# A change to a kernel

A Trainium2 kernel in raw Bass. Each change is traced through the code before it is run; then its result is given, and at the end why.

## The inputs

The reference program's inputs, by name, type and shape:

~~~text
x: float32 [6250, 512]
src: int32 [100000]
dst: int32 [100000]
L0_gnn_W1: float32 [512, 256]
L0_gnn_b1: float32 [256]
L0_gnn_W2: float32 [256, 512]
L0_gnn_b2: float32 [512]
L0_mix_kqv_w: float32 [512, 1536]
L0_mix_kqv_b: float32 [1536]
L0_mix_proj_w: float32 [512, 512]
L0_mix_proj_b: float32 [512]
L0_mix_n1_g: float32 [512]
L0_mix_n1_b: float32 [512]
L0_mix_n2_g: float32 [512]
L0_mix_n2_b: float32 [512]
L0_mix_mlp_w1: float32 [512, 512]
L0_mix_mlp_b1: float32 [512]
L0_mix_mlp_w2: float32 [512, 512]
L0_mix_mlp_b2: float32 [512]
L0_mix_w: float32 [256, 512]
L0_ffn_fc1_w: float32 [256, 512]
L0_ffn_fc1_b: float32 [256]
L0_ffn_fc2_w: float32 [256, 256]
L0_ffn_fc2_b: float32 [256]
~~~

## The kernel

This version passes the check below. Parts that the changes do not touch are left out, as marked.

~~~python
from contextlib import ExitStack
import numpy as np
import concourse.bass as bass
from concourse import mybir
F32, F32R, F16, BF16, I32 = (mybir.dt.float32, mybir.dt.float32r, mybir.dt.float16, mybir.dt.bfloat16,
                              mybir.dt.int32)
ALU, ACT = mybir.AluOpType, mybir.ActivationFunctionType
N, D, E = 6250, 512, 100000
P, NT = 125, 50
STEPS = NT // 2
HID, M, HL = 256, 256, 256
KC, KH = D // 128, HID // 128
RW = HID + 1
EDGE_ROWS, EDGE_COLS = P, E // P
COLS = 1024
PAIRS = E // 256 + NT
BP = 4
BATCHES = PAIRS // BP
RING = 3 * BP
# ... lines 20 to 45 left out
def pair_counts():
# ... lines 47 to 54 left out
    done = lambda v: start + sum(third[:v])
    assert done(len(third)) == PAIRS
    assert all(done(lag + u - 1) >= PAIRS - NT + 2 * u + 2 for u in range(STEPS))
    return turn, second, between, third, lag
def spread(count, parts):
# ... lines 60 to 71 stand in the diff
        self.j, self.s = u // 2, u % 2
        self.g = u + STEPS * max(0, phase - 1)
        self.n = self.g
        self.b, self.loads = self.n % 2, self.n // 2
def each_step(phase):
    return [Step(phase, u) for u in range(STEPS)]
def build_program(nc, d):
    ctx = ExitStack()
    with ctx:
# ... lines 81 to 85 left out
        def sem(name):
            counters.append(new_sem(name))
            return counters[-1]
# ... lines 89 to 92 left out
        ACC = sb("acc", NT * RW)
        STEP_WORDS, CONST_WORDS = 12736, 6600
        EDGE_WORDS, LATE_WORDS, ATT_WORDS = 2560, 2 * KC * (D + HID + M), 2 * KC * (2 * D + M)
        with ExitStack() as shared:
            WEIGHTS, STEP, CONST = (shared.enter_context(nc.sbuf_tensor("sb_" + name, [128, words], F32)) for name, words in (
# ... lines 98 to 102 left out
        XH, XL = sb("x_high", XT_WORDS), sb("x_low", XT_WORDS)
# ... lines 104 to 125 left out
        acc = ACC[:, :].rearrange("p (t f) -> p t f", f=RW)
# ... lines 127 to 151 left out
        gnn2_w, fc1e, fc2_w, hT3 = late(KH, D), late(2, HL), late(2, HL), late(2, KC, 2 * P)
# ... lines 153 to 161 left out
        ident = const(128)
        pmat = const(KH, D)
        b1_bc, bv_bc, bvp_bc, mb2_bc, b2_bc, fb2_bc = (
# ... lines 165 to 171 left out
        kqb, m1b, f1b, mean_w = const(2 * KC), const(KC), const(2), const(128)
# ... lines 173 to 177 left out
        stat6 = const(2, 6)
# ... lines 179 to 182 left out
        mvs, tiny, quiet, pool_tiny = const(2, 2), const(1), const(2), const(2)
        s1_ = carver(STEP)
        s1_(2, KC, 2 * P)
        xt = s1_(2, KC, 2 * P)
        xh, xl = (v[:, :].rearrange("p (s c r) -> p s c r", s=2, c=KC) for v in (XH, XL))
# ... lines 188 to 202 left out
        s3_ = carver(STEP)
        x3, y3, h3, gT3 = s3_(2, 2, D), s3_(2, 2, D), s3_(2, D), s3_(KC, 2 * P)
        z3 = x3
        z4 = [s3_(2, D) for _ in range(3)] + [v[:, s] for v in (x3, y3) for s in (0, 1)]
        z_of = lambda t: z4[SLOT[t.u]]
        accT, t4, xn4 = s3_(KH, 2 * P), s3_(D), s3_(D)
        ll, llT, gT4, dlt, quarter = s3_(HL), s3_(2, P), s3_(2, P), s3_(HL), s3_(HL)
        ve, rs, up, nm4, mv4 = s3_(2, 2), s3_(2, 2), s3_(2, 2), s3_(2, 2), s3_(2, 2, 2)
        nms = s3_(2)
        interp, fc1_t = (z4[h].rearrange("p a (b c) -> p (a b) c", c=HL) for h in (0, 1))
        bank = [ctx.enter_context(nc.psum_tensor(f"bank{i}", [128, 512], F32)) for i in range(6)]
# ... lines 214 to 219 stand in the diff
        table = nc.dram_tensor("hidden_rows", [N, HID], F32).ap()
        y_d = nc.dram_tensor("y_rows", [N, D], F32).ap()
        z_d = nc.dram_tensor("z_rows", [N, D], F32).ap()
# ... lines 223 to 225 left out
        all_engines = sem("phase_end")
        pair = lambda name: [sem(name + "0"), sem(name + "1")]
        e_in, c_in, proj_in, late_in, rows_in = (sem(n) for n in (
            "edges_in", "sort_consts_in", "proj_in", "late_in", "late_rows_in"))
        gnn_in, r_in, w_in, w2_in, v_in, iota_in = (new_sem(n) for n in (
            "r_weights_in", "norm_weights_in", "k_weights_in", "q_weights_in", "v_weights_in", "slot_numbers_in"))
# ... lines 232 to 238 stand in the diff
        split, k_mm, w_mm, w_ok, sq, ex, nx, v_mm, kpn_ok = (sem(n) for n in (
            "x_split", "kq_products", "kqw_products", "kqw_rows", "kq_squared", "exps",
            "square_sums", "v_products", "kp_scaled"))
        (h_rows, tr, h_t, feat, feat_c, r_up, r_ok, kadd, hk_mm, qn, qt, qtc,
         y_mm, y_read, zadd, z_ok, m_mm, hits, g_mm, g_add, x_high) = (sem(n) for n in (
# ... lines 244 to 246 left out
        r_high, r_low = sem("r_high_halves"), sem("r_low_halves")
        a_tr, a_t, a_mm = sem("acc_transposed"), sem("accT"), sem("w2_products")
        y_ok = pair("y_rows")
        with_b2, x1_ok, var_ok, rs_ok, llr, ll_tr, ll_t, f1, gl, f2, dl, xu, o_ok = (sem(n) for n in (
# ... lines 251 to 255 left out
        ev_fc = sem("fc_in")
        dve_self, pool_self = sem("dve_self"), sem("pool_self")
        dve_own = [sem(f"dve_own{i}") for i in range(4)]
# ... lines 259 to 268 left out
        def _(sp):
            def load_rows(t):
                sp.dma_start(x_in[0:P, t.b], x_d[:, t.u * 2:t.u * 2 + 2, :]).then_inc(x_ld[t.b], 16)
            def load_xt(t):
                sp.dma_start(xt[:, t.b].rearrange("p a b -> p (a b)"),
                             d["x_t"][:, t.u * (KC * 2 * P):(t.u + 1) * (KC * 2 * P)]).then_inc(xt_ld[t.b], 16)
# ... lines 275 to 284 left out
            for t, s in ((ident, "ident"), (iota_p, "iota_p"), (after_tile, "after_tile"), (part4, "part4")):
# ... lines 286 to 295 left out
            for t in each_step(1):
                sp.wait_ge(w_mm, t.g * 2 + 3)
# ... lines 298 to 305 left out
            for t in each_step(2):
                if t.u + 2 < STEPS:
                    sp.wait_ge(v_mm, t.u + 2)
                    load_xt(passes[t.n + 2])
                store_y(t)
            sp.wait_ge(v_mm, STEPS + 1)
# ... lines 312 to 321 left out
            def load_z(u):
                k = SLOT[u]
                if USE[u] > 0:
                    sp.wait_ge(o_st[k], 16 * USE[u] + 1)
                elif k < 3:
                    sp.wait_ge(ev("pe_fc1"), 1)
                else:
                    sp.wait_ge(zadd, STEPS + 1)
                    sp.wait_ge(h_rows, STEPS + 1)
                    z_stored(steps[STEPS - 2])
                    z_stored(steps[STEPS - 1])
                z_stored(steps[u])
                sp.dma_start(z4[k][0:P], rows(z_d)[:, u * 2:u * 2 + 2, :]).then_inc(z_ld[k], 16)
            def store_z(t):
                sp.wait_ge(z_ok, t.u + 2)
# ... lines 337 to 339 left out
            def late_io(v):
                a, b = v, v - LAG
                if 0 < a <= STEPS:
# ... lines 343 to 349 stand in the diff
                    load_xd(steps[a + 1].j, steps[a + 1].s)
                if a + 2 < STEPS:
                    sp.wait_ge(zadd, a + 2)
# ... lines 353 to 362 stand in the diff
                load_xd(0, s)
                load_yd(0, s)
            for t, s in ((mb2_bc, "L0_mix_mlp_b2"), (b2_bc, "L0_gnn_b2")):
# ... lines 366 to 370 left out
            for k in range(7):
                sp.wait_ge(o_st[k], 16 * SLOT.count(k) + 1)
        @block.gpsimd
        def _(pool):
            blank = float(np.array((KEY_BASE + BLANK_TILE) << (SRC_BITS + 7) | 127 << DST_BITS, np.int32).view(np.float32))
            def loads(done, pairs):
# ... lines 377 to 382 left out
            for odd, value in ((0, blank), (1, -blank)):
                pool.memset(keys[0].rearrange("p (h c) -> p h c", c=2)[:, :, odd], value).then_inc(ev("blanks"), 1)
# ... lines 385 to 391 left out
            def pool_seq(inst):
                pool_n[0] += 1
                inst.then_inc(pool_self, 1)
# ... lines 395 to 406 left out
            def low_halves(t):
                pool.wait_ge(r_high, t.u + 2)
                high, low = parted_h[t.b][0:P, :, 0:HID], parted_h[t.b][0:P, :, HID:2 * HID]
                pool.tensor_tensor(low, acc[0:P, t.u * 2:t.u * 2 + 2, 0:HID], high, ALU.subtract).then_inc(r_low, 1)
# ... lines 411 to 422 left out
            def gathers(end):
                for n in range(issued[0], min(end, PAIRS)):
                    if n == 0:
                        pool.wait_ge(w_mm, STEPS * 2 + 1)
                    if n >= RING:
                        pool.wait_ge(g_mm, n - RING + 2)
                    for h in (0, 1):
                        pool.indirect_dma_start(
                            out=ring[:, n % RING * 2 + h, 0:HID], out_offset=None, in_=table,
                            in_offset=bass.IndirectOffsetOnAxis(ap=row_of[:, n, h:h + 1], axis=0)
                            ).then_inc(gathered[n % RING], 16)
                issued[0] = max(issued[0], min(end, PAIRS))
# ... lines 435 to 462 stand in the diff
            pe.wait_ge(ev("consts"), 1)
            def mean(bk, raw, n):
# ... lines 465 to 472 left out
            mean(BA, gnn1_raw, HID).then_inc(made("gnn1_mean")[0], 1)
# ... lines 474 to 517 left out
            bias_row(BC, v_raw).then_inc(made("v_raw")[0], 1)
            means("q", q_raw, folded_q, vb_q, wt, (BG, BH[:, 0:M], BH[:, M:2 * M]))
            pe.wait_ge(*made("v_gained"))
            mean(BC, v_raw, D).then_inc(made("v_mean")[0], 1)
# ... lines 522 to 527 left out
            def k_products(t, m):
                if m == 0:
                    pe.wait_ge(split, t.n + 2)
                pe.wait_ge(sq, t.g * 2 + 1)
                product((BA, BE)[m][0:P, :], t, m, w1_parts, WK, D).then_inc(k_mm, 1)
                pe.wait_ge(w_ok, t.g * 2 + 1)
                pe.wait_ge(r_up, t.u * 2 + 1)
                product((BB, BF)[m][0:P, :], t, m, w1_parts, WR, HID + M).then_inc(w_mm, 1)
# ... lines 536 to 543 left out
            def sort_part(u):
# ... lines 545 to 549 left out
                elif u == SORTED + 2:
                    pe.wait_ge(ev("past"), 1)
                    pe.matmul(BH[:, 0:PAIRS], ones_h[0:NT, :], past[0:NT, :], start=True, stop=True).then_inc(ev("pe_tiles"), 1)
# ... lines 553 to 560 left out
            def phase1(t, last):
# ... lines 562 to 569 left out
                pe.wait_ge(x_ld[t.b], t.loads * 16 + 17)
# ... lines 571 to 598 left out
            def groups(count):
                for n in range(group_at[0], group_at[0] + count):
                    if n % BP == 0:
                        pe.wait_ge(hits, n // BP + 2)
                    pe.wait_ge(gathered[n % RING], 32 * (n // RING + 1))
                    if n >= 2:
                        pe.wait_ge(g_add, n)
                    for h in (0, 1):
                        bk, one_hot, row = (BE, BH)[n % 2], hit[n // BP % 2][:, n % BP * 2 + h, :], ring_h[:, n % RING * 2 + h]
                        if h == 0:
                            pe.matmul(bk[0:P, 0:RW], one_hot, row[:, LOW_AND_ONE], start=True, stop=False)
                        mm = pe.matmul(bk[0:P, 0:HID], one_hot, row[:, HIGH], start=False, stop=False)
                        if h == 1:
                            mm = pe.matmul(bk[0:P, 0:RW], one_hot, row[:, LOW_AND_ONE], start=False, stop=True)
                    mm.then_inc(g_mm, 1)
                group_at[0] += count
            def phase2(t, last):
                banks, counts = (BC, BD), spread(SECOND[t.u], 8)
                for m in (0, 1):
# ... lines 618 to 625 left out
                    if m == 1:
                        mm.then_inc(v_mm, 1)
# ... lines 628 to 680 left out
            pe.wait_ge(g_add, group_at[0] + 1)
# ... lines 682 to 689 left out
            def transposes(t):
                pe.wait_ge(h_rows, t.g + 2)
                pe.wait_ge(h_t, t.g * 2 + 1)
                for bk, cs in ((BF, (0, 1)), (BG, (2, 3))):
                    for i, c in enumerate(cs):
                        for m in (0, 1):
                            last = pe.transpose(bk[:, i * 250 + m * P:i * 250 + m * P + P],
                                                h3[0:P, m, c * 128:(c + 1) * 128], ident[0:P, 0:P])
                    last.then_inc(tr, 1)
            def features(t, i):
                bk = (BA, BB)[i]
                pe.wait_ge(h_t, t.g * 2 + 3)
                pe.wait_ge(feat_c, t.g * 2 + i + 1)
                if i == 1:
                    pe.wait_ge(dl, max(1, t.u - LAG + 1))
                for c in (2 * i, 2 * i + 1):
                    for k in range(KC):
                        last = pe.matmul(bk[:, (c % 2) * 250:(c % 2) * 250 + 2 * P],
                                         mlp1_w[:, k, c * 128:(c + 1) * 128], hT3[:, t.s, k, :],
                                         start=k == 0, stop=k == KC - 1)
                last.then_inc(feat, 1)
            def mlp2(t, i):
                pe.wait_ge(feat_c, t.u * 2 + i + 2)
                for m in (0, 1):
                    for k in (2 * i, 2 * i + 1):
                        mm = pe.matmul((BC, BD)[m][0:P, :], gT3[:, k, m * P:(m + 1) * P], mlp2_w[:, k, :],
                                       start=k == 0, stop=k == KC - 1)
                if i == 1:
                    mm.then_inc(m_mm, 1)
            def tail_weights():
                pe.wait_ge(ev_fc, 33)
                for i in range(2):
                    for k in range(i, i + 3):
                        mm = pe.matmul(BC[:, i * HL:(i + 1) * HL], interp[:, k, i * 128:(i + 1) * 128], fc1_t[:, k, :],
                                       start=k == i, stop=k == i + 2)
# ... lines 725 to 736 stand in the diff
                pe.wait_ge(a_t, t.u + 2)
                for m in (0, 1):
# ... lines 739 to 744 stand in the diff
                pe.wait_ge(z_ok, min(STEPS, t.u + LAG) + 1)
                for c in (0, 1):
                    mm = pe.transpose(BC[:, c * P:(c + 1) * P], ll[0:P, c * 128:(c + 1) * 128], ident[0:P, 0:P])
                mm.then_inc(ll_tr, 1)
            def fc1(t):
                pe.wait_ge(ll_t, t.u + 2)
# ... lines 751 to 762 stand in the diff
            steps = each_step(0)
            transposes(steps[0])
# ... lines 765 to 804 stand in the diff
            act.wait_ge(ev("consts"), 1)
            def stats(t):
                act.wait_ge(x_ld[t.b], t.loads * 16 + 17)
                act.wait_ge(st_sq, t.u + 1)
                for i in (0, 1):
                    act.activation(stat_junk[0:P, i], x_in[0:P, t.b, i], ACT.Copy,
                                   accum_out=sum_x[0:P, bass.ds(t.u * 2 + i, 1)]).then_inc(st_sum, 1)
                act.wait_ge(st_sum, t.u * 2 + 3)
                act.activation(nmean[0:P, bass.ds(t.u * 2, 2)], sum_x[0:P, bass.ds(t.u * 2, 2)], ACT.Copy,
                               scale=-1.0 / D).then_inc(st_mean, 1)
# ... lines 815 to 819 left out
            def copy_hT(t, dst):
                for i, bk in ((0, BF), (1, BG)):
                    act.wait_ge(tr, t.g * 2 + i + 2)
                    act.copy(dst[:, t.s, 2 * i:2 * i + 2, :].rearrange("p a b -> p (a b)"), bk[:, 0:500]).then_inc(h_t, 1)
            def exps(t, banks, used):
# ... lines 825 to 829 left out
                act.activation(nxd[0:P, :], hsq[0:P, :], ACT.Copy, scale=-0.5).then_inc(nx, 1)
                act.wait_ge(nx, t.g + 2)
                used(t)
                for m in (0, 1):
                    act.wait_ge(w_ok, t.g * 2 + m + 2)
                    act.activation(kp[0:P, m], kw[0:P, m], ACT.Exp, bias=nxd[0:P, m:m + 1]).then_inc(ex, 1)
            def next_step(t):
                return Step(t.phase, t.u + 1)
            def high_parts(t, used, value):
                act.wait_ge(xt_ld[t.b], t.loads * 16 + 17)
                act.wait_ge(used, value + 1)
                act.copy(xh[:, t.b].bitcast(F32R), xt[:, t.b]).then_inc(x_high, 1)
# ... lines 842 to 844 left out
            for t in each_step(1):
# ... lines 846 to 848 left out
                exps(t, (BA, BE), lambda t: act.wait_ge(kadd, t.u + 1))
# ... lines 850 to 855 left out
                act.activation(acc[0:P, t.u * 2:t.u * 2 + 2, 0:HID], rt[0:P], ACT.Relu).then_inc(r_ok, 1)
                act.wait_ge(r_st[t.b], 16 * (t.u // 2) + 1)
                act.activation(parted_h[t.b][0:P, :, 0:HID], rt[0:P], ACT.Relu).then_inc(r_high, 1)
                if 0 < t.u < STEPS - 1:
                    stats(next_step(t))
                if t.u == SORTED + 5:
                    act.wait_ge(ev("rows_listed"), 1)
                    for raw, off, n in ((v_raw, WV, D), (q_raw, WQ, D), (folded_q, WQW, M)):
                        mm = act.copy(w2_parts[:, 0, :, off:off + n].bitcast(F32R), raw)
                    mm.then_inc(ev("qv_high"), 1)
            def phase2(t, last):
                exps(t, (BA, BG), lambda t: act.wait_ge(qn, t.u + 1))
# ... lines 868 to 873 stand in the diff
            act.activation(tmp_a[0:P, :], mv[0:P, :, 1], ACT.Sqrt, bias=eps_c[0:P, 1:2]).then_inc(ev("a_s3"), 1)
            act.wait_ge(ev("v_s3"), 1)
            def norm_rows(t):
                act.wait_ge(y_ld[t.s], t.j * 16 + 17)
                act.wait_ge(tr, t.g * 2 + 1)
                for m in (0, 1):
                    last = act.activation(h3[0:P, m], y3[0:P, t.s, m], ACT.Identity,
                                          scale=s12[0:P, t.u * 2 + m:t.u * 2 + m + 1], bias=nm12[0:P, t.u * 2 + m:t.u * 2 + m + 1])
                last.then_inc(h_rows, 1)
            def gelus(t, i):
                act.wait_ge(feat, t.g * 2 + i + 2)
                for c in (2 * i, 2 * i + 1):
                    mm = act.activation(gT3[:, c, :], (BA, BB)[i][:, (c % 2) * 250:(c % 2) * 250 + 250], ACT.Gelu,
                                        bias=m1b[:, c:c + 1])
                mm.then_inc(feat_c, 1)
# ... lines 889 to 895 stand in the diff
                act.copy(llT.rearrange("p a b -> p (a b)"), BC[:, 0:2 * P]).then_inc(ll_t, 1)
            def tail_gelus(t):
# ... lines 898 to 917 stand in the diff
            norm_rows(steps[0])
            copy_hT(steps[0], hT3)
            for v in range(LAST):
                a, b = v, v - LAG
# ... lines 922 to 927 left out
                    gelus(steps[a], 0)
                if 0 <= b < STEPS:
# ... lines 930 to 947 stand in the diff
            n_self = [0]
            def seq(inst):
                n_self[0] += 1
                inst.then_inc(dve_self, 1)
                dve.wait_ge(dve_self, n_self[0] + 1)
# ... lines 953 to 974 left out
            def sort_op(inst):
                sort_n[0] += 1
                inst.then_inc(sort_ok, 1)
# ... lines 978 to 1031 left out
            def low_parts(t):
                dve.wait_ge(x_high, t.n + 2)
                dve.tensor_tensor(xl[:, t.b].bitcast(F32R), xt[:, t.b], xh[:, t.b], ALU.subtract).then_inc(split, 1)
# ... lines 1035 to 1106 left out
            class Chain:
                def __init__(self, s, per):
                    self.sem, self.per = s, per
                def start(self, t):
                    self.t, self.n = t, 0
                def __call__(self, inst):
                    self.n += 1
                    inst.then_inc(self.sem, 1)
                def wait(self):
# ... lines 1116 to 1138 stand in the diff
                    last_keys = sorted_keys.bitcast(I32).rearrange("p (q c) -> p q c", c=256)[:, :, 255]
                    ts(last_bits, last_keys, SRC_BITS + 7, ALU.logical_shift_right)
                    ts(last_tile, last_bits, float(KEY_BASE), ALU.subtract)
                    dve.tensor_tensor(within, last_tile.unsqueeze(2).to_broadcast([128, 4, NT]),
                                      iota_p[:, 0:NT].unsqueeze(1).to_broadcast([128, 4, NT]), ALU.is_le
# ... lines 1144 to 1149 left out
                elif u == SORTED + 1:
# ... lines 1151 to 1153 left out
                    dve.tensor_scalar(past[0:NT, :], iota_g[0:NT, :], end_g[0:NT, 0:1], None, ALU.is_ge).then_inc(ev("past"), 1)
# ... lines 1155 to 1177 left out
            for t in each_step(1):
# ... lines 1179 to 1185 left out
                for m in (0, 1):
                    kqw_rows(t, m, (BB, BF)[m][0:P, HID:HID + M], bkw_bc, m + 1)
                    dve.wait_ge(r_high, t.u + 1)
                    dve.scalar_tensor_tensor(out=rt[0:P, m], in0=(BB, BF)[m][0:P, 0:HID], scalar=s1[0:P, t.u * 2 + m:t.u * 2 + m + 1],
                                             in1=b1_bc[0:P, :], op0=ALU.mult, op1=ALU.add).then_inc(r_up, 1)
# ... lines 1191 to 1193 left out
                dve.tensor_tensor(kps[0:P], kps[0:P], kp[0:P], ALU.add).then_inc(kadd, 1)
# ... lines 1195 to 1203 left out
            def add_groups(count):
                for n in range(added[0], added[0] + count):
                    if n % BP == 0:
                        _, here = nc.values_load_multi_w_load_instructions(
                            pair_off[0:1, n:n + BP], engines=[mybir.EngineType.DVE], min_val=0, max_val=(NT - 1) * RW,
                            skip_runtime_bounds_check_because="the offsets are clamped where they are written")
                        offs.update(zip(range(n, n + BP), here))
                    dve.wait_ge(g_mm, n + 2)
                    if n > 0:
                        dve.wait_ge(g_add, n + 1)
                    dst = ACC[0:P, bass.ds(offs[n], RW)]
                    dve.tensor_tensor(dst, dst, (BE, BH)[n % 2][0:P, 0:RW], ALU.add).then_inc(g_add, 1)
                    if n % BP == BP - 1 and n // BP + 2 < BATCHES:
                        one_hots(n // BP + 2)
                added[0] += count
            dve.wait_ge(w_mm, STEPS * 2 + 1)
# ... lines 1220 to 1228 left out
            add_groups(TURN // 2)
            dve.wait_ge(ev("qv_high"), 1)
            for raw, off, n in ((v_raw, WV, D), (q_raw, WQ, D), (folded_q, WQW, M)):
                mm = dve.tensor_tensor(w2_parts[:, 1, :, off:off + n].bitcast(F32R), raw, w2_parts[:, 0, :, off:off + n],
                                       ALU.subtract)
# ... lines 1234 to 1240 stand in the diff
                own.wait()
                own(dve.tensor_scalar(tiny[0:1, 0:1], stat6[0:1, 0, 0:1], 1.0, None, ALU.mult))
                for m in (0, 1):
# ... lines 1244 to 1250 stand in the diff
            dve.wait_ge(ev("pe_kptv"), 1)
            for i, bk in ((0, BC), (1, BD)):
                dve.tensor_copy(kptv[:, 2 * i:2 * i + 2, :].rearrange("p a b -> p (a b)"), bk[:, :])
            dve.drain().then_inc(ev("kptv"), 1)
            q_rows(Step(2, 0))
# ... lines 1256 to 1260 left out
            def phase2(t, more, last):
                counts = spread(SECOND[t.u], 8)
# ... lines 1263 to 1267 left out
                own2.wait()
                own2(dve.tensor_scalar(den[0:P, :], den[0:P, :], 256.0 * EPS_ATTN, None, ALU.add))
                own2.wait()
                own2(dve.reciprocal(rden[0:P, :], den[0:P, :]))
                own2.wait()
                own2(dve.tensor_tensor(rden[0:P, :], rden[0:P, :], sinv12[0:P, bass.ds(t.u * 2, 2)], ALU.mult))
                own2.wait()
                dve.wait_ge(qt, t.u + 1)
                for m in (0, 1):
                    mm = dve.tensor_scalar(kpn[0:P, m], kp[0:P, m], rden[0:P, m:m + 1], None, ALU.mult)
                mm.then_inc(qn, 1)
# ... lines 1279 to 1287 stand in the diff
                dve.wait_ge(y_st[t.s], t.j * 16 + 1)
                for m, bk in enumerate((BC, BD)):
                    dve.wait_ge(y_mm, t.u * 2 + m + 2)
                    dve.scalar_tensor_tensor(out=y_out[0:P, t.s, m], in0=bk[0:P, :], scalar=s12[0:P, bass.ds(t.u * 2 + m, 1)],
                                             in1=bvp_bc[0:P, :], op0=ALU.mult, op1=ALU.add).then_inc(y_read, 1)
                    add_groups(counts[6 + m])
                dve.wait_ge(y_read, t.u * 2 + 3)
                row_stats(y_out[0:P, t.s], t, own2).then_inc(y_ok[t.s], 1)
# ... lines 1296 to 1312 left out
            own3, own4 = Chain(dve_own[2], 1), Chain(dve_own[3], 8)
            dve.wait_ge(rows_in, 7 * 16 + 1)
            seq(dve.tensor_scalar(fb2_bc[:, :], fb2_bc[:, :], 0.5, None, ALU.mult))
            def skip_rows(t):
# ... lines 1317 to 1319 left out
                dve.tensor_tensor(z3[0:P, t.s], x3[0:P, t.s], y3[0:P, t.s], ALU.add).then_inc(zadd, 1)
# ... lines 1321 to 1323 left out
            def z_rows(t):
                own3.wait()
                dve.wait_ge(m_mm, t.u + 2)
                for m, bk in ((0, BC), (1, BD)):
                    mm = dve.tensor_tensor(z3[0:P, t.s, m], z3[0:P, t.s, m], bk[0:P, :], ALU.add)
                mm.then_inc(z_ok, 1)
            def add_b2(t):
                dve.wait_ge(z_ld[SLOT[t.u]], 16 * USE[t.u] + 17)
                dve.wait_ge(g_add, PAIRS - NT + 2 * t.u + 2 + 1)
                z = z_of(t)
                for m in (0, 1):
                    mm = dve.scalar_tensor_tensor(out=z[0:P, m], in0=b2_bc[0:P, :], scalar=acc[0:P, t.u * 2 + m, HID:RW],
                                                  in1=z[0:P, m], op0=ALU.mult, op1=ALU.add)
                mm.then_inc(with_b2, 1)
# ... lines 1338 to 1354 stand in the diff
                    mm = dve.bn_aggr(mv4[0:P, t.s, m, :], stat6[0:P, m, :])
                own4(mm)
                own4.wait()
                dve.tensor_scalar(ve[0:P, t.s], mv4[0:P, t.s, :, 1], EPS1, None, ALU.add).then_inc(var_ok, 1)
            def ll_rows(t):
                z = z_of(t)
# ... lines 1361 to 1371 stand in the diff
                dve.wait_ge(ll_tr, t.u + 1)
                dve.scalar_tensor_tensor(out=ll[0:P], in0=cols[:, :, 0], scalar=nms[0:P, t.s:t.s + 1], in1=cols[:, :, 1],
                                         op0=ALU.add, op1=ALU.add).then_inc(llr, 1)
                dve.wait_ge(llr, t.u + 2)
                own4(dve.scalar_tensor_tensor(out=quarter[0:P], in0=ll[0:P], scalar=-0.25, in1=fb2_bc[0:P, :],
                                              op0=ALU.mult, op1=ALU.add))
# ... lines 1378 to 1389 stand in the diff
                    o = z_of(t)[0:P, m].rearrange("p (c m) -> p c m", m=2)
                    mm = dve.tensor_tensor(o, o, dlt[0:P].unsqueeze(2).to_broadcast([P, HL, 2]), ALU.add)
                mm.then_inc(o_ok, 1)
            steps = each_step(0)
# ... lines 1394 to 1414 stand in the diff
    "L0_mix_proj_b": (D,), "L0_mix_n1_g": (D,), "L0_mix_n1_b": (D,), "L0_mix_n2_g": (D,), "L0_mix_n2_b": (D,),
    "L0_mix_mlp_w1": (D, D), "L0_mix_mlp_b1": (D,), "L0_mix_mlp_w2": (D, D), "L0_mix_mlp_b2": (D,),
    "L0_ffn_fc1_b": (HL,), "L0_ffn_fc2_b": (HL,),
# ... lines 1418 to 1453 left out
~~~

## The check

Each version is built for the chip and then run in the instruction-level simulator with its race detector on. The run must end, and the outputs must be finite and agree with the reference within bounds. A version can fail by a data race, a semaphore race, a deadlock, NaN or inf, wrong values, a read of memory that it has not written, or a refusal by the build. The simulator fills memory that was never written with NaN and refuses most reads of bytes that still belong to an earlier tile.

## Change 1, to the kernel above

~~~diff
--- before.py
+++ after.py
@@ -60,12 +60,11 @@
     return [count * (i + 1) // parts - count * i // parts for i in range(parts)]
 TURN, SECOND, BETWEEN, THIRD, LAG = pair_counts()
 LAST = STEPS + LAG
-MORE_SLOTS = STEPS + 5 - LAG
+MORE_SLOTS = STEPS + 3 - LAG
 SLOT = [u % 3 if u < MORE_SLOTS else (3 + u - MORE_SLOTS) % 7 for u in range(STEPS)]
 USE = [SLOT[:u].count(SLOT[u]) for u in range(STEPS)]
-GATHERED = next(v for v in range(LAST) if TURN + sum(SECOND) + BETWEEN + sum(THIRD[:v]) + RING >= PAIRS)
-BY_POOL = GATHERED + 2 - LAG
-assert MORE_SLOTS >= 4 and BY_POOL > MORE_SLOTS
+IN_BANKS = STEPS - LAG + 1
+assert MORE_SLOTS >= 4 and IN_BANKS >= 1
 class Step:
     def __init__(self, phase, u):
         self.phase, self.u = phase, u
@@ -214,6 +213,14 @@
         BA, BB, BC, BD, BE, BF = bank
         turn_bank = ctx.enter_context(nc.psum_tensor("turn_bank", [128, COLS], F32))
         BG, BH = turn_bank[:, 0:512], turn_bank[:, 512:1024]
+        def x1_of(t, m):
+            if t.u < IN_BANKS:
+                return z_of(t)[0:P, m]
+            return ((BF, BG), (BA, BD))[t.u % 2][m][0:P, :]
+        def sums_bank(t):
+            return BF if t.u <= IN_BANKS else BB
+        def fc1_out(t):
+            return BD if t.u + LAG < STEPS else BC[:, 2 * P:4 * P]
         def rows(t):
             return t.rearrange("(p t) f -> p t f", t=NT)
         x_d, out_d = rows(d["x"]), rows(d["out"])
@@ -232,7 +239,7 @@
         x_ld, xt_ld, x3_ld, y_ld = (pair(n) for n in ("x_in", "xT_in", "x3_in", "y_in"))
         r_st, y_st, z_st = (pair(n) for n in ("r_stored", "y_stored", "z_stored"))
         z_ld, o_st = ([sem(f"{n}{k}") for k in range(7)] for n in ("z_in", "out_stored"))
-        pool_b2, pool_o, b2_rows = sem("z_with_b2_by_pool"), sem("out_rows_by_pool"), sem("b2_rows")
+        up_ok = sem("x1_up")
         gathered = [new_sem(f"gathered{k}") for k in range(RING)]
         st_sum, st_mean, st_sq, scaled = (sem(n) for n in ("stat_sums", "stat_means", "stat_squares", "row_scales"))
         sort_ok, sort_tr = sem("sort_exchanges"), sem("keys_transposed")
@@ -343,7 +350,10 @@
                     store_z(steps[a - 1])
                 if 0 <= b + 2 < MORE_SLOTS:
                     load_z(b + 2)
-                if MORE_SLOTS <= b + 4 < STEPS:
+                if v == STEPS:
+                    for u in range(MORE_SLOTS, b + 5):
+                        load_z(u)
+                elif v > STEPS and b + 4 < STEPS:
                     load_z(b + 4)
                 if 0 < a and a + 1 < STEPS:
                     z_stored(steps[a - 1])
@@ -353,10 +363,7 @@
                     sp.wait_ge(h_rows, a + 2)
                     load_yd(steps[a + 2].j, steps[a + 2].s)
                 if 0 <= b < STEPS:
-                    if b < BY_POOL:
-                        sp.wait_ge(o_ok, b + 2)
-                    else:
-                        sp.wait_ge(pool_o, b - BY_POOL + 2)
+                    sp.wait_ge(o_ok, b + 2)
                     sp.dma_start(out_d[:, b * 2:b * 2 + 2, :], z4[SLOT[b]][0:P]).then_inc(o_st[SLOT[b]], 16)
             steps = each_step(0)
             for s in (0, 1):
@@ -435,28 +442,12 @@
             def roots(t):
                 pool.wait_ge(var_ok, t.u + 2)
                 pool.tensor_tensor(rs[0:P, t.s], ve[0:P, t.s], neg_half[0:P, :], ALU.pow).then_inc(rs_ok, 1)
-            def out_rows(t):
-                pool.wait_ge(dl, t.u + 2)
-                pool.wait_ge(xu, t.u + 2)
-                for m in (0, 1):
-                    o = z_of(t)[0:P, m].rearrange("p (c m) -> p c m", m=2)
-                    mm = pool.tensor_tensor(o, o, dlt[0:P].unsqueeze(2).to_broadcast([P, HL, 2]), ALU.add)
-                mm.then_inc(pool_o, 1)
-            def add_b2(t):
-                pool.wait_ge(z_ld[SLOT[t.u]], 16 * USE[t.u] + 17)
-                pool.wait_ge(b2_rows, t.u - BY_POOL + 2)
-                z = z_of(t)[0:P]
-                pool.tensor_tensor(z, z, h3[0:P], ALU.add).then_inc(pool_b2, 1)
             steps = each_step(0)
             for v in range(LAST):
                 gathers(TURN + sum(SECOND) + BETWEEN + sum(THIRD[:v]) + RING)
                 b = v - LAG
                 if 0 <= b + 1 < STEPS:
                     roots(steps[b + 1])
-                if BY_POOL <= b < STEPS:
-                    out_rows(steps[b])
-                if BY_POOL <= b + 2 < STEPS:
-                    add_b2(steps[b + 2])
         @block.tensor
         def _(pe):
             pe.wait_ge(ev("counters_set"), 1)
@@ -725,12 +716,15 @@
                 mm.then_inc(ev("pe_fc1"), 1)
                 pe.wait_ge(ev("a_fc1"), 1)
             def acc_transposes(t):
-                pe.wait_ge(h_t, min(2 * STEPS, (t.u + LAG) * 2) + 1)
-                pe.wait_ge(x1_ok, t.u + 1)
+                if t.u <= IN_BANKS:
+                    pe.wait_ge(h_t, min(2 * STEPS, (t.u + LAG) * 2) + 1)
+                    pe.wait_ge(x1_ok, t.u + 1)
+                else:
+                    pe.wait_ge(dl, t.u - 1)
                 pe.wait_ge(g_add, PAIRS - NT + 2 * t.u + 2 + 1)
                 for c in range(KH):
                     for m in (0, 1):
-                        mm = pe.transpose(BF[:, c * 250 + m * P:c * 250 + (m + 1) * P],
+                        mm = pe.transpose(sums_bank(t)[:, c * 250 + m * P:c * 250 + (m + 1) * P],
                                           acc[0:P, t.u * 2 + m, c * 128:(c + 1) * 128], ident[0:P, 0:P])
                 mm.then_inc(a_tr, 1)
             def w2_products(t):
@@ -739,6 +733,24 @@
                     for c in range(KH):
                         mm = pe.matmul((BF, BG)[m][0:P, :], accT[:, c, m * P:(m + 1) * P], gnn2_w[:, c, :],
                                        start=c == 0, stop=c == KH - 1)
+                mm.then_inc(a_mm, 1)
+            def x1_opened(t, m):
+                pe.wait_ge(with_b2, t.u + 2)
+                if t.u >= IN_BANKS + 2:
+                    pe.wait_ge(xu, t.u)
+                    pe.wait_ge(llr, t.u)
+                else:
+                    pe.wait_ge(h_t, 2 * STEPS + 1)
+                    pe.wait_ge(x1_ok, IN_BANKS + 1)
+                    pe.wait_ge(feat_c, 2 * STEPS + 1)
+                    pe.wait_ge(z_ok, STEPS + 1)
+                pe.matmul(x1_of(t, m), ident[0:P, 0:P], z_of(t)[0:P, m], start=True, stop=False)
+            def x1_products(t):
+                pe.wait_ge(a_t, t.u + 2)
+                for m in (0, 1):
+                    for c in range(KH):
+                        mm = pe.matmul(x1_of(t, m), accT[:, c, m * P:(m + 1) * P], gnn2_w[:, c, :],
+                                       start=False, stop=c == KH - 1)
                 mm.then_inc(a_mm, 1)
             def ll_transposes(t):
                 pe.wait_ge(llr, t.u + 2)
@@ -751,12 +763,14 @@
                 pe.wait_ge(gl, t.u + 1)
                 for h in (0, 1):
                     for i in (0, 1):
-                        mm = pe.matmul(BD[:, h * P:(h + 1) * P], fc1e[:, i, h * 128:(h + 1) * 128], llT[:, i, :],
+                        mm = pe.matmul(fc1_out(t)[:, h * P:(h + 1) * P], fc1e[:, i, h * 128:(h + 1) * 128], llT[:, i, :],
                                        start=i == 0, stop=i == 1)
                 mm.then_inc(f1, 1)
             def fc2(t):
                 pe.wait_ge(gl, t.u + 2)
                 pe.wait_ge(dl, t.u + 1)
+                if t.u + LAG >= STEPS:
+                    pe.wait_ge(a_t, min(STEPS, t.u + 3) + 1)
                 for c in (0, 1):
                     mm = pe.matmul(BB[0:P, 0:HL], gT4[:, c, :], fc2_w[:, c, :], start=c == 0, stop=c == 1)
                 mm.then_inc(f2, 1)
@@ -765,40 +779,55 @@
             for v in range(LAST):
                 a, b = v, v - LAG
                 counts = spread(THIRD[v], 4)
-                if 0 <= b + 1 < STEPS and a < STEPS:
-                    acc_transposes(steps[b + 1])
                 if a < STEPS:
+                    if 0 <= b + 1:
+                        acc_transposes(steps[b + 1])
                     features(steps[a], 0)
                     groups(counts[0])
-                if 0 <= b + 1 < STEPS:
-                    w2_products(steps[b + 1])
-                if a >= STEPS:
-                    groups(counts[0] + counts[1])
-                if 0 <= b < STEPS:
-                    ll_transposes(steps[b])
-                if a < STEPS:
+                    if 0 <= b + 1:
+                        w2_products(steps[b + 1])
+                    if 0 <= b:
+                        ll_transposes(steps[b])
                     features(steps[a], 1)
-                if 0 <= b < STEPS:
-                    fc1(steps[b])
-                if a < STEPS:
+                    if 0 <= b:
+                        fc1(steps[b])
                     groups(counts[1])
                     pe.wait_ge(z_ok, a + 1)
                     if a == 2:
                         tail_weights()
-                    if b >= 0:
+                    if 0 <= b:
                         pe.wait_ge(gl, b + 2)
                     mlp2(steps[a], 0)
-                groups(counts[2])
-                if 0 <= b < STEPS:
+                    groups(counts[2])
+                    if 0 <= b:
+                        fc2(steps[b])
+                    mlp2(steps[a], 1)
+                    if a + 1 < STEPS:
+                        pe.wait_ge(x1_ok, max(0, b + 2) + 1)
+                        transposes(steps[a + 1])
+                    groups(counts[3])
+                    if a + 1 == STEPS:
+                        acc_transposes(steps[b + 2])
+                else:
+                    more = b + 2 < STEPS
+                    if a == STEPS:
+                        for m in (0, 1):
+                            x1_opened(steps[b + 1], m)
+                        x1_products(steps[b + 1])
+                    ll_transposes(steps[b])
+                    if more:
+                        acc_transposes(steps[b + 2])
+                        x1_opened(steps[b + 2], 0)
+                    groups(counts[0])
+                    fc1(steps[b])
+                    if more:
+                        x1_opened(steps[b + 2], 1)
+                    groups(counts[1])
                     fc2(steps[b])
-                if a < STEPS:
-                    mlp2(steps[a], 1)
-                if a + 1 < STEPS:
-                    pe.wait_ge(x1_ok, max(0, b + 2) + 1)
-                    transposes(steps[a + 1])
-                groups(counts[3])
-                if a + 1 >= STEPS and b + 2 < STEPS:
-                    acc_transposes(steps[b + 2])
+                    groups(counts[2])
+                    if more:
+                        x1_products(steps[b + 2])
+                    groups(counts[3])
         @block.scalar
         def _(act):
             act.wait_ge(ev("counters_set"), 1)
@@ -868,6 +897,10 @@
                 act.wait_ge(qt, t.u + 2)
                 act.wait_ge(y_mm, t.u * 2 + 1)
                 act.copy(qpT.rearrange("p a b -> p (a b)"), BF[:, 0:500]).then_inc(qtc, 1)
+                if t.u + 2 < STEPS:
+                    high_parts(Step(2, t.u + 2), v_mm, t.u + 1)
+            for u in (0, 1):
+                high_parts(Step(2, u), w_mm, STEPS * 2)
             for t in each_step(2):
                 phase2(t, t.u == STEPS - 1)
             phase_end(act, 1)
@@ -889,7 +922,7 @@
             def copy_accT(t):
                 act.wait_ge(a_tr, t.u + 2)
                 act.wait_ge(a_mm, t.u + 1)
-                act.copy(accT.rearrange("p a b -> p (a b)"), BF[:, 0:500]).then_inc(a_t, 1)
+                act.copy(accT.rearrange("p a b -> p (a b)"), sums_bank(t)[:, 0:500]).then_inc(a_t, 1)
             def copy_llT(t):
                 act.wait_ge(ll_tr, t.u + 2)
                 act.wait_ge(f1, t.u + 1)
@@ -898,20 +931,15 @@
                 act.wait_ge(f1, t.u + 2)
                 act.wait_ge(f2, t.u + 1)
                 for h in (0, 1):
-                    mm = act.activation(gT4[:, h, :], BD[:, h * P:(h + 1) * P], ACT.Gelu, bias=f1b[:, h:h + 1])
+                    mm = act.activation(gT4[:, h, :], fc1_out(t)[:, h * P:(h + 1) * P], ACT.Gelu, bias=f1b[:, h:h + 1])
                 mm.then_inc(gl, 1)
-            def counted_b2(t):
-                act.wait_ge(g_add, PAIRS - NT + 2 * t.u + 2 + 1)
-                act.wait_ge(tr, STEPS * 2 + 1)
-                act.wait_ge(pool_b2, t.u - BY_POOL + 1)
-                for m in (0, 1):
-                    mm = act.activation(h3[0:P, m], b2_bc[0:P, :], ACT.Copy, scale=acc[0:P, t.u * 2 + m, HID:RW])
-                mm.then_inc(b2_rows, 1)
             def scaled_rows(t):
-                act.wait_ge(llr, t.u + 2)
+                act.wait_ge(up_ok, t.u + 2)
+                if t.u < IN_BANKS:
+                    act.wait_ge(llr, t.u + 2)
                 z = z_of(t)
                 for m in (0, 1):
-                    mm = act.activation(z[0:P, m], z[0:P, m], ACT.Identity, scale=up[0:P, t.s, m:m + 1],
+                    mm = act.activation(z[0:P, m], x1_of(t, m), ACT.Identity, scale=up[0:P, t.s, m:m + 1],
                                         bias=nm4[0:P, t.s, m:m + 1])
                 mm.then_inc(xu, 1)
             steps = each_step(0)
@@ -930,18 +958,21 @@
                     copy_llT(steps[b])
                 if a < STEPS:
                     gelus(steps[a], 1)
+                elif b + 2 < STEPS:
+                    copy_accT(steps[b + 2])
                 if 0 <= b < STEPS:
                     tail_gelus(steps[b])
+                if 0 <= b < IN_BANKS:
                     scaled_rows(steps[b])
                 if a == 2:
                     act.wait_ge(ev("pe_fc1"), 1)
                     act.activation(fc1e.rearrange("p a b -> p (a b)"), BC[:, :], ACT.Copy, scale=0.5).then_inc(ev("a_fc1"), 1)
                 if a + 1 < STEPS:
                     copy_hT(steps[a + 1], hT3)
-                elif b + 2 < STEPS:
+                elif a + 1 == STEPS:
                     copy_accT(steps[b + 2])
-                    if b + 2 >= BY_POOL:
-                        counted_b2(steps[b + 2])
+                if a >= STEPS and b + 1 < STEPS:
+                    scaled_rows(steps[b + 1])
         @block.vector
         def _(dve):
             dve.wait_ge(ev("counters_set"), 1)
@@ -1116,23 +1147,12 @@
                     dve.wait_ge(self.sem, self.t.u * self.per + self.n + 1)
             def next_step(t):
                 return Step(t.phase, t.u + 1)
-            def split_x(t, used, value, own):
-                dve.wait_ge(xt_ld[t.b], t.loads * 16 + 17)
-                dve.wait_ge(used, value + 1)
-                own(dve.tensor_copy(xh[:, t.b].bitcast(F32R), xt[:, t.b]))
-                own.wait()
-                dve.tensor_tensor(xl[:, t.b].bitcast(F32R), xt[:, t.b], xh[:, t.b], ALU.subtract).then_inc(split, 1)
             def kqw_rows(t, m, bk, row, ready):
                 dve.wait_ge(w_mm, t.g * 2 + ready + 1)
                 dve.wait_ge(ex, t.g * 2 + 1)
                 dve.scalar_tensor_tensor(out=kw[0:P, m], in0=bk, scalar=s12[0:P, t.u * 2 + m:t.u * 2 + m + 1],
                                          in1=row[0:P, :], op0=ALU.mult, op1=ALU.add).then_inc(w_ok, 1)
             own1 = Chain(dve_own[0], 1)
-            class Once:
-                def __call__(self, inst):
-                    seq(inst)
-                def wait(self):
-                    pass
             def rank_part(u):
                 if u == SORTED:
                     dve.wait_ge(sort_ok, sort_n[0] + 1)
@@ -1234,7 +1254,7 @@
             seq(mm)
             dve.drain().then_inc(ev("qv_split"), 1)
             for u in (0, 1):
-                split_x(Step(2, u), w_mm, STEPS * 2, Once())
+                low_parts(Step(2, u))
             def row_stats(rows_sb, t, own):
                 for m in (0, 1):
                     own(dve.bn_stats(stat6[0:P, m, :], rows_sb[:, m, :]))
@@ -1244,7 +1264,7 @@
                     own(dve.bn_aggr(mvs[0:P, m, :], stat6[0:P, m, :]))
                 own.wait()
                 return dve.tensor_copy(mv[0:P, bass.ds(t.u * 2, 2), :], mvs[0:P])
-            own2 = Chain(dve_own[1], 11)
+            own2 = Chain(dve_own[1], 10)
             def q_rows(t):
                 for m in (0, 1):
                     kqw_rows(t, m, BB[0:P, m * M:(m + 1) * M], bqw_bc, 2)
@@ -1279,9 +1299,7 @@
                 add_groups(counts[0] + counts[1])
                 add_groups(counts[2] + counts[3] + counts[4])
                 if more:
-                    split_x(Step(2, t.u + 2), v_mm, t.u + 1, own2)
-                else:
-                    own2(dve.memset(quiet[0:1, last:last + 1], 0.0))
+                    low_parts(Step(2, t.u + 2))
                 if not last:
                     q_rows(next_step(t))
                 add_groups(counts[5])
@@ -1338,17 +1356,15 @@
             def x1_rows(t):
                 own4.start(t)
                 z = z_of(t)
-                if t.u < BY_POOL:
+                dve.wait_ge(a_mm, t.u + 2)
+                if t.u < IN_BANKS:
                     dve.wait_ge(with_b2, t.u + 2)
-                else:
-                    dve.wait_ge(pool_b2, t.u - BY_POOL + 2)
-                dve.wait_ge(a_mm, t.u + 2)
-                for m in (0, 1):
-                    mm = dve.tensor_tensor(z[0:P, m], z[0:P, m], (BF, BG)[m][0:P, :], ALU.add)
-                mm.then_inc(x1_ok, 1)
-                dve.wait_ge(x1_ok, t.u + 2)
-                for m in (0, 1):
-                    own4(dve.bn_stats(stat6[0:P, m, :], z[0:P, m]))
+                    for m in (0, 1):
+                        mm = dve.tensor_tensor(z[0:P, m], z[0:P, m], (BF, BG)[m][0:P, :], ALU.add)
+                    mm.then_inc(x1_ok, 1)
+                    dve.wait_ge(x1_ok, t.u + 2)
+                for m in (0, 1):
+                    own4(dve.bn_stats(stat6[0:P, m, :], x1_of(t, m)))
                 own4.wait()
                 own4(dve.tensor_scalar(tiny[0:1, 0:1], stat6[0:1, 0, 0:1], 1.0, None, ALU.mult))
                 for m in (0, 1):
@@ -1361,11 +1377,11 @@
                 dve.wait_ge(rs_ok, t.u + 2)
                 own4(dve.scalar_tensor_tensor(out=nm4[0:P, t.s], in0=mv4[0:P, t.s, :, 0], scalar=-1.0, in1=rs[0:P, t.s],
                                               op0=ALU.mult, op1=ALU.mult))
-                dve.tensor_scalar(up[0:P, t.s], rs[0:P, t.s], 1.0, None, ALU.add)
-                own4(dve.tensor_scalar(xn4[0:P], z[0:P, 1], rs[0:P, t.s, 1:2], None, ALU.mult))
+                dve.tensor_scalar(up[0:P, t.s], rs[0:P, t.s], 1.0, None, ALU.add).then_inc(up_ok, 1)
+                own4(dve.tensor_scalar(xn4[0:P], x1_of(t, 1), rs[0:P, t.s, 1:2], None, ALU.mult))
                 own4.wait()
                 dve.tensor_scalar(nms[0:P, t.s:t.s + 1], nm4[0:P, t.s, 0:1], nm4[0:P, t.s, 1:2], 2.0, ALU.add, ALU.mult)
-                own4(dve.scalar_tensor_tensor(out=t4[0:P], in0=z[0:P, 0], scalar=rs[0:P, t.s, 0:1],
+                own4(dve.scalar_tensor_tensor(out=t4[0:P], in0=x1_of(t, 0), scalar=rs[0:P, t.s, 0:1],
                                               in1=xn4[0:P], op0=ALU.mult, op1=ALU.add))
                 own4.wait()
                 cols = t4[0:P].rearrange("p (c m) -> p c m", m=2)
@@ -1378,12 +1394,8 @@
                 own4.wait()
             def out_rows(t):
                 dve.wait_ge(f2, t.u + 2)
-                if t.u > BY_POOL:
-                    dve.wait_ge(pool_o, t.u - BY_POOL + 1)
                 dve.scalar_tensor_tensor(out=dlt[0:P], in0=BB[0:P, 0:HL], scalar=0.5, in1=quarter[0:P],
                                          op0=ALU.mult, op1=ALU.add).then_inc(dl, 1)
-                if t.u >= BY_POOL:
-                    return
                 dve.wait_ge(dl, t.u + 2)
                 dve.wait_ge(xu, t.u + 2)
                 for m in (0, 1):
@@ -1394,21 +1406,35 @@
             for v in range(LAST):
                 a, b = v, v - LAG
                 counts = spread(THIRD[v], 4)
-                if 0 <= b + 1 < min(STEPS, BY_POOL):
-                    add_b2(steps[b + 1])
                 if a < STEPS:
+                    if 0 <= b + 1:
+                        add_b2(steps[b + 1])
                     skip_rows(steps[a])
-                if 0 <= b + 1 < STEPS:
-                    x1_rows(steps[b + 1])
-                add_groups(counts[0] + counts[1])
-                if 0 <= b < STEPS:
+                    if 0 <= b + 1:
+                        x1_rows(steps[b + 1])
+                    add_groups(counts[0] + counts[1])
+                    if 0 <= b:
+                        out_rows(steps[b])
+                    if 0 <= b + 1:
+                        ll_rows(steps[b + 1])
+                    add_groups(counts[2])
+                    z_rows(steps[a])
+                    add_groups(counts[3])
+                else:
+                    if a == STEPS:
+                        add_b2(steps[b + 1])
+                        add_b2(steps[b + 2])
+                    if b + 1 < STEPS:
+                        x1_rows(steps[b + 1])
+                    if a > STEPS and b + 3 < STEPS:
+                        add_b2(steps[b + 3])
+                    add_groups(counts[0] + counts[1])
+                    if b + 1 < STEPS:
+                        ll_rows(steps[b + 1])
                     out_rows(steps[b])
-                if 0 <= b + 1 < STEPS:
-                    ll_rows(steps[b + 1])
-                add_groups(counts[2])
-                if a < STEPS:
-                    z_rows(steps[a])
-                add_groups(counts[3])
+                    if a == STEPS:
+                        add_b2(steps[b + 3])
+                    add_groups(counts[2] + counts[3])
 IN_SHAPES = {
     "x": (N, D), "src": (E,), "dst": (E,), "L0_gnn_W1": (D, HID), "L0_gnn_b1": (HID,), "L0_gnn_W2": (HID, D),
     "L0_gnn_b2": (D,), "L0_mix_kqv_w": (D, 3 * D), "L0_mix_kqv_b": (3 * D,), "L0_mix_proj_w": (D, D),
~~~

### Trace

1. The diff, hunk by hunk.
- MORE_SLOTS becomes 28-LAG. BY_POOL and GATHERED go, and IN_BANKS = 26-LAG appears.
- New helpers: `x1_of` (z slot, or BF/BG or BA/BD), `sums_bank` (BF or BB), `fc1_out` (BD or BC[:, 250:500]).
- Semaphores pool_b2, pool_o and b2_rows go; `up_ok` comes.
- SP: z loads for slots 3 and up start at v=25, and every output store waits on o_ok.
- Pool: out_rows and add_b2 are removed.
- PE: new waits in acc_transposes and fc2, new x1_opened and x1_products, and a new tail order.
- ACT: phase 2 high_parts, copy_accT bank and place, gelu source, scaled_rows source and waits.
- DVE: split_x becomes low_parts, own2 goes from 11 to 10, x1_rows and ll_rows read banks, and the tail loop is reordered.

2. Phase 2 split. Is x_high counted correctly? Step(2,0) has n=25, and `low_parts` waits x_high>=27. Phase 1 supplies 25 increments and the new ACT call the 26th, with counters based at 1. ACT waits w_mm>=51 for u=0,1, then v_mm>=u+2 for step u+2, before writing xh. DVE writes xl only after x_high, so the PE readers of the old halves are finished. Middle trip t.u=10: ACT waits v_mm>=12, meaning step 10's products are done, and writes slot b of step 12. This closes.

3. own2 count. Both arms of the removed `if more` put in exactly one own2 increment (split_x's copy, or the memset). `low_parts` puts in none, so 11-1=10. The Chain stays consistent.

4. z slots. At v=25, b=25-LAG. `load_z(b + 2)` takes u=27-LAG, the last three-slot step, and the new loop takes 28-LAG and 29-LAG into slots 3 and 4. At v=26 it takes 30-LAG, so none is skipped. Slot 0 is next filled by u=32-LAG at v=28. Its former user is at most 27-LAG, whose store is issued by v=27. The o_st wait closes the reuse, and z_stored with zadd>=26 and h_rows>=26 closes the first use of x3 and y3.

5. BB sharing in the tail. acc_transposes(t) waits `dl, t.u - 1`, so step t-3 has been read, and that was the last fc2 issued. fc2(b) waits a_t>=b+4, so accT of b+2 has been copied out. On the last trips `min(STEPS, ...)+1` gives 26, which is reachable. Features in BB ended with feat_c>=51 before mlp2(24,1). Closed.

6. BC sharing. fc1(b) follows ll_t>=b+2, so it writes after copy_llT has read. ll_transposes(b+1) comes after fc2(b), whose gl>=b+2 wait covers the gelu read of BC[:, 250:500]. z_ok>=26 covers the mlp2 contents. Closed.

7. x1 banks. From IN_BANKS+2 on, x1_opened(t) waits xu>=t and llr>=t, so both readers of step t-2 are finished. For t=IN_BANKS the waits are with_b2, h_t, x1_ok, feat_c and z_ok, none of which follows copy_accT(IN_BANKS), the read of BF. If IN_BANKS is even, BF would be overwritten while it still holds sums; if odd, the target is BA/BD and `a_t` in x1_products protects BF. LAG is left out, so this stays conditional. In the start=True, start=False chain the two halves are in different banks and the sums of the steps above IN_BANKS go to BB (those of IN_BANKS go to BF, a trip before its chain opens), so no second start clears an open group.

8. scaled_rows for t>=IN_BANKS waits only up_ok. nm4 is issued just before `up` on the FIFO Vector queue. ACT may then read an x1 bank while DVE reads it for xn4 or t4. Nothing is corrupted by data order, but the Trainium skill's PSUM page says that two engines reading one bank and quadrant together also collide. Whether the race detector reports two reads is not shown. It is a possible fault, dependent on timing.

9. acc_transposes(b+2) now precedes the PE groups of trip v, and for a > STEPS add_b2(b+3) precedes DVE's adds. Could either wait on an add issued behind it? The assertion promises done(LAG+u-1), which for u=b+2 is done(v+1). The new place needs done(v). THIRD is left out, so a hang can be neither shown nor excluded here.

10. DVE tail order, single buffers. `ll, llT, gT4, dlt, quarter = ... s3_(HL), s3_(HL)` gives one `quarter`. ll_rows(t) writes it: `own4(dve.scalar_tensor_tensor(out=quarter[0:P], in0=ll[0:P], scalar=-0.25, ...`. out_rows(t) reads it: `in0=BB[0:P, 0:HL], scalar=0.5, in1=quarter[0:P]`. With a<STEPS the order is out_rows(b), then ll_rows(b+1), so quarter still holds b.

11. Now the else branch: `if b + 1 < STEPS: ll_rows(steps[b + 1])` and then `out_rows(steps[b])`.
- v=24: ll_rows(25-LAG) leaves quarter for 25-LAG.
- v=25, b=25-LAG: ll_rows(26-LAG) overwrites quarter, then out_rows(25-LAG) reads it, so dlt mixes fc2 of one step with ll of the next.
- A middle trip b does the same with b+1.
- Last trip b=24: ll_rows is skipped, but quarter already held 24 and was used wrongly for 23. Step 24 itself is right.

Does a wait or second copy save it? `own4.wait()` after the write makes the overwrite complete. The slice carries no step index, and no diff line touches the definition. Can ll_rows(b+1) complete before fc2(b)? It needs ll_tr>=b+2, given by ll_transposes(b), and rs_ok from Pool. Both are available, so the order really runs.

12. Size of the error. out takes `+ dlt` on both halves of each column pair. The error is -0.25*(ll(b+1)-ll(b)), where ll comes from normalised rows of unrelated nodes and so is of order one. It covers the output rows of steps 25-LAG to 23. It is finite and far above rounding.

13. Other operands: `up_ok` is incremented once per step. The identity matmul reads z rows on partitions 0:125 and writes 512 fp32, which is one bank. DVE's bn_stats and tensor ops take one PSUM tensor input each. These are legal.

14. Weighing. The `quarter` overwrite is certain on every schedule once the tail runs. The hang, the BF overwrite and the bank collision depend on lines or detector behaviour left out. The forecast is finite but wrong output rows in the tail steps.

Verdict before the run: it gives wrong values (chance of passing: 5 in 100).

### Result

The version failed with a data race.

~~~text
PsumBankConflict: PSUM bank conflict (core 0): Activation READ(bank3) and the earlier DVE READ(bank3) both use PSUM bank 3, partitions 0-31, and nothing orders them: the earlier instruction is DVE instruction #1780 and engine Activation is only synchronized with DVE instructions through #1779.
Prior Instruction I-21525 : DVE TensorScalarPtr out=[dt.float32@sb_step_set+10208:[[12736, 125], [1, 512]]] in=[dt.float32@bank3_set:[[512, 125], [1, 512]], dt.float32@sb_step_set+12011:[[12736, 125], [1, 1]]] op0=AluOpType.mult reverse0=False op1=AluOpType.bypass reverse1=False apply_transpose=False is_tensor_scalar_addr=False is_scalar_tensor_tensor=False is_tensor_tensor_scan=False negate_second_output=False  update:S[s_dve_own3]++1
Current Instruction I-14767 : ACT Activation out=[dt.float32@sb_step_set+6632:[[12736, 125], [1, 512]]] in=[dt.float32@bank3_set:[[512, 125], [1, 512]], dt.float32@sb_step_set+12027:[[12736, 125], [1, 1]], dt.float32@sb_step_set+12019:[[12736, 125], [1, 1]], 0] func=ActivationFunctionType.Identity  update:S[s_x1_scaled]++1
~~~

## Trying a fix

Step 8: DVE #1780 is the `xn4` read of bank3, BD; ACT is synchronized only through #1779, `up`. `llr`, after `t4`, must gate every `scaled_rows`, covering both banks. Step 11's `quarter` overwrite is cured too: `out_rows(b)` must precede `ll_rows(b+1)`.

~~~diff
--- before.py
+++ after.py
@@ -936,6 +936,5 @@
             def scaled_rows(t):
                 act.wait_ge(up_ok, t.u + 2)
-                if t.u < IN_BANKS:
-                    act.wait_ge(llr, t.u + 2)
+                act.wait_ge(llr, t.u + 2)
                 z = z_of(t)
                 for m in (0, 1):
@@ -1430,7 +1429,7 @@
                         add_b2(steps[b + 3])
                     add_groups(counts[0] + counts[1])
+                    out_rows(steps[b])
                     if b + 1 < STEPS:
                         ll_rows(steps[b + 1])
-                    out_rows(steps[b])
                     if a == STEPS:
                         add_b2(steps[b + 3])
~~~

`llr` follows both bank reads, and `ll_rows(b+1)` needs only `ll_transposes(b)`, so the added wait closes no cycle. `out_rows(b)` needs `fc2(b)` and `scaled_rows(b)`, neither of which needs `ll_rows(b+1)`; `quarter` is read before its overwrite. The remaining risks are the group counts of step 9 and the BF parity of step 7, which rest on left-out values. An odd step with output slot 0 in the message makes an odd IN_BANKS likely. Chance of passing: 76 in 100.

The patched version passed the check.

The pass confirms that both hunks together satisfy the check; the patched version was not run on a chip. The patch cures the two faults named above, and neither hunk was tested alone. It gives up scaling beside the `xn4` and `t4` reads, and `ll_rows(b+1)` before the wait for `fc2(b)`. "must precede" is too strong: a second `quarter` slot, with a wait on `o_ok` before the `dlt` write, would do. "needs only `ll_transposes(b)`" is false: `dve.wait_ge(rs_ok, t.u + 2)`. The odd IN_BANKS was a guess at left-out lines.

## Why change 1 failed

The deciding rule is the check's: two engines' accesses to one PSUM bank and quadrant have to be ordered, and the Trainium skill's PSUM page says the same of a read against a read. Before the change `scaled_rows` read z in SBUF and waited `llr` on every step. A chip could be harmed whenever the reads overlap: by that page they raise `PSUM_COLLISION` and mostly return wrong data.

The second rule is for a single buffer: its last read has to come before the next step's write.

The trace in hindsight. Step 8 found the exact pair and then mis-weighed it. It said "Nothing is corrupted by data order" and that the detector's treatment of two reads "is not shown". The PSUM page it cited says colliding reads return wrong data, and the check counts an unordered bank conflict as a race. The missing edge was visible: `up_ok` is raised one instruction before the `xn4` read. Step 14 then called it detector-dependent and put `quarter` first. A conflict is met during the run, whereas wrong outputs show only when they are compared.

The second fault, in steps 10 to 12, follows from printed lines: in the tail `ll_rows(steps[b + 1])` overwrites `quarter` before `out_rows(steps[b])` reads it. The patched version restores the order of the `a < STEPS` branch. The effect of the overwrite alone was not run, so its size is step 12's estimate.

The doubts of steps 7 and 9 concern places that the patch leaves unchanged, and the patched version passes the check, so neither was a fault there.

To carry over. When an engine's read moves from SBUF to a PSUM bank, check that it is ordered, before or after, against every other engine's access to the same bank and quadrant, reads included, and not only after the write of its scalar operand. Rank an unordered pair of reads there as a race.
